# A change to a kernel

A Trainium2 kernel in raw Bass. Each change is traced through the code before it is run; then its result is given, and at the end why.

## The inputs

The reference program's inputs, by name, type and shape:

~~~text
x: float32 [8, 256, 256]
ctx_2048: float32 [8, 77, 512]
mask_BxS2_ik0: int32 [8, 77]
mask_BxS2_if0: int32 [8, 77]
L0_xattn_b: float32 [1]
L0_ffn_gate_w: float32 [256, 8]
L0_ffn_Wg: float32 [8, 256, 704]
L0_ffn_Wu: float32 [8, 256, 704]
L0_ffn_Wd: float32 [8, 704, 256]
L0_ffn_Sg: float32 [256, 352]
L0_ffn_Su: float32 [256, 352]
L0_ffn_Sd: float32 [352, 256]
L1_xattn_W_in: float32 [256, 256]
L1_xattn_b_in: float32 [256]
L1_xattn_g_res: float32 [256]
L1_xattn_g_init: float32 [512]
L1_ffn_gate_w: float32 [32, 256]
L1_ffn_e_bias: float32 [32]
L1_ffn_up_w: float32 [32, 128, 256]
L1_ffn_down_w: float32 [32, 256, 128]
L1_ffn_shared_up_w: float32 [512, 256]
L1_ffn_shared_down_w: float32 [256, 512]
~~~

## The kernel

This version passes the check below. Parts that the changes do not touch are left out, as marked.

~~~python
from contextlib import ExitStack
import numpy as np
import concourse.bass as bass
from concourse import mybir
F32 = mybir.dt.float32
BF16 = mybir.dt.bfloat16
I32 = mybir.dt.int32
U32 = mybir.dt.uint32
ALU = mybir.AluOpType
ACT = mybir.ActivationFunctionType
AX = mybir.AxisListType
P = 128
B, S, D = 8, 256, 256
NT = B * S // P
NG = NT // 4
GB = (0, 4, 8, 12, NT)
NR = len(GB) - 1
KV = 77
NH, DH = 8, 32
E0, I0, IS0 = 8, 704, 352
E1 = 32
NBLK = NT * 2 + E0 - 1
WE = 4 * I0 + 6 * D
WSH = 4 * IS0 + 3 * D
SC = 4
TOPK = 6
RW = 300
RW0, TRASH0 = D + 4, NBLK * P + P
RK, RC, RT6 = D, D + 8, D + 40
NB1 = (B * S * TOPK + E1 * (P - 1)) // P
TRASH = P * P + P
LOW = -3.0e38
EARLY = 12
LATE = NT - EARLY
EPS = 1e-5
RSQ_MAGIC = 1597463007.0
RSQ_SCALE = 64.0 / 9.0
CHAIN = 9
CI = 0
CL = CI + P
CT = CL + 77
CT2 = CT + 77
CIO = CT2 + 512
CTC = CIO + NBLK
CJ = CTC + 2
CTR = CJ + 1
CIM = CTR + P
CLO = CIM + 16
CT6 = CLO + 64
CT0 = CT6 + NT
NC_ = CT0 + NT
def shape_constants():
    c = np.zeros((P, NC_ + RW), np.float32)
    c[:, CI:CI + P] = np.eye(P, dtype=np.float32)
    eps = np.float32(0.001)
    dt = -np.log(-np.expm1(-eps), dtype=np.float32)
    a = np.exp(-dt, dtype=np.float32)
    b = np.exp(-eps, dtype=np.float32)
    j = np.arange(KV)
    gap = j[None, :] - j[:, None]
    low = np.where(gap >= 0, np.float64(a) ** np.maximum(gap, 0), 0.0) * np.float64(b)
    c[:KV, CL:CL + KV] = np.where(low < 1e-37, 0.0, low)
    c[:KV, CT:CT + KV] = gap >= 0
    t = np.arange(S)
    for k in range(2):
        c[:, CT2 + k * S:CT2 + (k + 1) * S] = (np.arange(P)[:, None] + k * P) <= t[None, :]
        c[:, CTC + k] = np.arange(P) + k * P
    c[:, CIO:CIO + NBLK] = np.arange(NBLK)
    c[:, CJ] = np.arange(P)
    c[:, CTR:CTR + P] = np.arange(P)[:, None] < np.arange(P)[None, :]
    c[:, CIM:CIM + 16] = np.arange(16) * P
    e = np.arange(8)
    c[:, CLO:CLO + 64] = (e[None, :] < e[:, None]).reshape(-1)
    c[:, CT0:CT0 + NT] = (np.arange(NT)[None, :] * P + np.arange(P)[:, None]) * 2 + TRASH0
    c[:, CT6:CT6 + NT] = (np.arange(NT)[None, :] * P + np.arange(P)[:, None]) * TOPK + TRASH
    return c
class Queue:
    def __init__(self, sem):
        self.sem, self.count, self.items, self.met = sem, 0, [], {}
    def __call__(self, fn, *after, sig=True):
        for w in after:
            if w is None:
                continue
            sem, value = w
            if self.met.get(sem.name, 0) < value:
                self.met[sem.name] = value
                self.items.append((None, sem, value))
        self.items.append((fn, self.sem if sig else None, 1))
        if sig:
            self.count += 1
        return (self.sem, self.count)
    def wait(self, w):
        sem, value = w
        if self.met.get(sem.name, 0) < value:
            self.met[sem.name] = value
            self.items.append((None, sem, value))
    def dma(self, fn, sem, value, *after):
        self(fn, *after, sig=False)
        self.items[-1] = (fn, sem, 16)
        return (sem, value)
    def begin(self, n):
        self.number, self.outer, self.parts, self.ends = n, self.items, [], []
        self.at = self.count, dict(self.met)
    def part(self, skipped=0):
        self.count, self.met, self.items = self.at[0], dict(self.at[1]), []
        if skipped:
            self.wait((self.sem, self.count))
            self.items.append((lambda e: e.nop(), self.sem, skipped))
            self.count += skipped
    def keep(self, limit):
        self.parts.append((limit, self.items))
        self.ends.append((self.count, self.met))
    def join(self):
        self.items = self.outer + [(self.number, None, self.parts)]
        self.met = {k: min(m.get(k, 0) for c, m in self.ends) for k in self.ends[0][1]}
    def run(self, eng, items):
        for fn, sem, value in items:
            if isinstance(value, list):
                self.choose(eng, fn(), value)
            elif fn is None:
                eng.wait_ge(sem, value)
            else:
                ins = fn(eng)
                if sem is not None:
                    ins.then_inc(sem, value)
    def choose(self, eng, n, parts):
        limit, items = parts[0]
        if len(parts) == 1:
            self.run(eng, items)
            return
        with eng.If(n <= limit):
            self.run(eng, items)
        with eng.Else():
            self.choose(eng, n, parts[1:])
    def issue(self, eng):
        self.run(eng, self.items)
def build(nc, x, ctxt, mask, plT, b0, gate0, w0, w0s, winT, b_in, g_res, g_init, gate1, e_bias, w1, consts, out):
    xd = x.rearrange("b (s p) d -> p (b s) d", p=P)
    od = out.rearrange("b (s p) d -> p (b s) d", p=P)
    DX = nc.dram_tensor("sorted_x", (NBLK * P, RW0), F32).ap()
    DY = nc.dram_tensor("sorted_y", (TRASH0 + B * S * 2, D), F32).ap()
    DS = nc.dram_tensor("patches", (2, KV + 1, B * D), F32).ap()
    DX1 = nc.dram_tensor("rows_in", (P * P + 1, RW), F32).ap()
    DY1 = nc.dram_tensor("rows_out", (TRASH + B * S * TOPK, D), F32).ap()
    with ExitStack() as st:
        def alloc(st, name, shape, dt=F32):
            return st.enter_context(nc.sbuf_tensor(name, shape, dt))
        def sb(name, shape, dt=F32):
            return alloc(st, name, shape, dt)
        def sem(name):
            return st.enter_context(nc.semaphore(name))
        pe, act, dve, pool, sp = (Queue(sem("s_" + n)) for n in ("pe", "act", "dve", "pool", "sp"))
        X = sb("X", [P, NT, D])
        CC = sb("CC", [P, NC_])
        IDB = sb("IDB", [P, P], BF16)
        TRB = sb("TRB", [P, P], BF16)
        ONB = sb("ONB", [P, P], BF16)
        EB = sb("EB", [P, 32])
        B0 = sb("B0", [P, 1])
        G0 = sb("G0", [P, 2, 8])
        G1 = sb("G1", [P, 2, 32])
        GR = sb("GR", [P, 2])
        BNS = sb("BNS", [P, 4, 6])
        MV = sb("MV", [P, NT, 2])
        VE = sb("VE", [P, NT])
        RS = sb("RS", [P, NT])
        RT = sb("RT", [P, NT])
        RI = sb("RI", [P, NT], I32)
        RI2 = sb("RI2", [P, NT], I32)
        R2 = sb("R2", [P, NT])
        XT = sb("XT", [P, 2, 2, P])
        XTR = sb("XTR", [P, 2, 2, P])
        M8 = sb("M8", [P, 8])
        RD = sb("RD", [P, 8])
        PR = sb("PR", [P, 2, NT])
        SLOT = sb("SLOT", [P, 2, NT], U32)
        TAB = sb("TAB", [1, NBLK + 1], I32)
        PB = st.enter_context(nc.psum_tensor("PB", [P, 8, 512], F32))
        s_x = [sem(f"s_x{i}") for i in range(NG)]
        s_in = {n: sem("s_in_" + n) for n in ("cc", "b0", "ctx0", "ctx1", "mask", "pl", "sm", "gi", "bin", "win", "ws", "w5", "w4", "dp")}
        s_w = [sem(f"s_w{i}") for i in range(4)]
        s_w1 = [sem(f"s_w1{i}") for i in range(5)]
        s_row = [sem(f"s_row{i}") for i in range(NR)]
        s_pad = sem("s_pad")
        s_xb = [sem(f"s_xb{i}") for i in range(6)]
        s_yb = [sem(f"s_yb{i}") for i in range(16)]
        s_y6 = [sem(f"s_y6{i}") for i in range(11)]
        s_xs = [sem(f"s_xs{i}") for i in range(3)]
        s_zero, s_spill, s_out = (sem(n) for n in ("s_zero", "s_spill", "s_out"))
        s_sc = [sem(f"s_sc{i}") for i in range(NG)]
        s_ga = [sem(f"s_ga{i}") for i in range(4)]
        ident = CC[:, CI:CI + P]
        one = ExitStack()
        WS = sb("WS", [P, WSH])
        WK = sb("WK", [P, 5152])
        BIG = alloc(one, "BIG", [P, E0, WE])
        ROOM = BIG[:, 5:8, :].rearrange("p e c -> p (e c)")
        CX = ROOM[0:KV, 0:4096].rearrange("k (b d) -> k b d", b=B)
        A = ROOM[:, 4096:8320]
        DPA = ROOM[0:KV + 1, 8320:10368].rearrange("k (b d) -> k b d", b=B)
        SELA = ROOM[0:KV + 1, 10368:12416]
        MB = ROOM[:, 12416:13032]
        SS = WK[:, 0:2 * NH * KV].rearrange("p (a h k) -> p a h k", a=2, h=NH)
        PT = WK[0:KV, 1232:2256]
        OT = WK[:, 2256:2512].rearrange("p (h d) -> p h d", h=NH)
        KB = WK[:, 2512:3744].rearrange("p (b c h k) -> p b c h k", b=2, c=2, h=4)
        VA = WK[0:KV, 3744:4272].rearrange("k (b h d) -> k b h d", b=2, h=NH)
        XN = WK[:, 4272:4784].rearrange("p (a d) -> p a d", a=2)
        MI = WK[:, 0:B * KV].bitcast(I32)
        XNA = BIG[:, 4, 0:NT * RW0].rearrange("p (t d) -> p t d", t=NT)
        PLT = WK[0:KV, 4784:4792]
        PLI = WK[0:KV, 4792:4800].bitcast(I32)
        GI = WK[0:KV, 4800:5056]
        def load(name, k, dst, src, q=sp, *after):
            return q.dma(lambda e: e.dma_start(dst, src), s_in[name], 16 * k, *after)
        t_x = [sp.dma(lambda e: e.dma_start(X[:, 0:4, :], xd[:, 0:4, :]), s_x[0], 16)] + [None] * (NG - 1)
        t_cc = load("cc", 1, CC[:], consts[:, 0:NC_])
        cxd = ctxt.rearrange("b k d -> k b d")
        t_mask = load("mask", 1, MI, mask.rearrange("b k -> (b k)").partition_broadcast(P), act)
        t_b0 = load("b0", 1, B0[:], b0.partition_broadcast(P))
        t_cx = [load("ctx0", 1, CX[:, 0:2, :], cxd[:, 0:2, :], act), load("ctx1", 1, CX[:, 2:B, :], cxd[:, 2:B, :], act)]
        t_pl = load("pl", 1, PLI, plT, act)
        t_gi = load("gi", 1, GI, g_init[0:D].partition_broadcast(KV), act)
        for g in range(1, NG):
            t_x[g] = sp.dma(lambda e, g=g: e.dma_start(X[:, 4 * g:4 * g + 4, :], xd[:, 4 * g:4 * g + 4, :]), s_x[g], 16)
        load("sm", 1, EB[:], e_bias.partition_broadcast(P))
        load("sm", 2, GR[:], g_res)
        load("sm", 3, G0[:], gate0)
        load("sm", 4, G1[:], gate1)
        t_sm = (s_in["sm"], 64)
        t_bin = load("bin", 1, DPA[KV:KV + 1, :, :], b_in.unsqueeze(0).unsqueeze(0).broadcast_to([1, B, D]))
        t_wsh = load("ws", 1, WS[:], w0s)
        t_w = [sp.dma(lambda e, j=j: e.dma_start(BIG[:, j, :], w0[j]), s_w[j], 16) for j in range(4)]
        def whole(steps):
            while True:
                try:
                    next(steps)
                except StopIteration as end:
                    return end.value
        def rsqrt_steps(v, y, *after):
            n, m = v.shape[-1], v.shape[0]
            ri, ri2, rt = RI[0:m, 0:n], RI2[0:m, 0:n], RT[0:m, 0:n]
            t = dve(lambda e: e.tensor_scalar(ri, v.bitcast(I32), 1, None, ALU.logical_shift_right), *after)
            yield 0
            t = dve(lambda e: e.tensor_scalar(ri2, ri, -1.0, RSQ_MAGIC, ALU.mult, ALU.add), t)
            y0 = ri2.bitcast(F32)
            for fn in (lambda e: e.tensor_tensor(rt, y0, y0, ALU.mult),
                       lambda e: e.tensor_tensor(rt, rt, v, ALU.mult),
                       lambda e: e.scalar_tensor_tensor(rt, rt, -10.0 / 3.0, rt, ALU.add, ALU.mult),
                       lambda e: e.scalar_tensor_tensor(y, rt, 5.0, y0, ALU.add, ALU.mult),
                       lambda e: e.scalar_tensor_tensor(rt, y, -0.5 / RSQ_SCALE, y, ALU.mult, ALU.mult),
                       lambda e: e.tensor_tensor(rt, rt, v, ALU.mult),
                       lambda e: e.scalar_tensor_tensor(y, rt, 1.5, y, ALU.add, ALU.mult)):
                yield 0
                t = dve(fn, t)
            return t
        def rsqrt(v, y, *after):
            return whole(rsqrt_steps(v, y, *after))
        t_idb = dve(lambda e: e.tensor_copy(IDB[:], ident), t_cc)
        t_trb = dve(lambda e: e.tensor_copy(TRB[:], CC[:, CTR:CTR + P]), t_cc)
        t_onb = pool(lambda e: e.memset(ONB[:], 1.0))
        t_kb0 = pool(lambda e: e.memset(WK[:, 2512:3744], 0.0))
        t_va0 = pool(lambda e: e.memset(WK[0:KV, 3744:4272], 1.0))
# ... lines 264 to 290 left out
        def first_norm(g):
            for i in range(4 * g, 4 * g + 4):
                dve(lambda e, i=i: e.bn_stats(BNS[:, i % 4, :], X[:, i, :]), t_x[g], *bn[-4:])
            for i in range(4 * g, 4 * g + 4):
                t = dve(lambda e, i=i: e.bn_aggr(MV[:, i, :], BNS[:, i % 4, :]), (dve.sem, dve.count - 3))
# ... lines 296 to 535 left out
        def routing():
# ... lines 537 to 580 left out
            for i in range(NT):
                for k in range(2):
                    pool.dma(lambda e, i=i, k=k: e.indirect_dma_start(
                        out=DX, out_offset=bass.IndirectOffsetOnAxis(ap=SLOT[:, k, i:i + 1], axis=0),
                        in_=XNA[:, i, :], in_offset=None), s_sc[i // 4],
# ... lines 586 to 635 left out
                R[n]["to"] = dve(lambda e: e.tensor_tensor(DEST[:, i:i + 1], DT[:, i % 4, 0:1], DT[:, i % 4, 1:2],
                                                           ALU.add), t, t1)
        def up(n):
            kind, i = items[n]
            if kind == "b":
                if i == 0:
                    for t in (*t_w, Z["tab"]):
                        pe.wait(t)
# ... lines 644 to 681 left out
        def down(n):
# ... lines 683 to 699 left out
            else:
                R[n]["y"] = dve(lambda e: e.tensor_scalar(YS[:, i % 2, :], PB[:, 7, 0:D], DT[:, i % 4, 2:3], None, ALU.mult),
                                R[n]["dn"], r(n - 2, "ys"), Z["pr"], R[n]["w"])
                R[n]["ys"] = pool.dma(lambda e: e.indirect_dma_start(
                    out=DY, out_offset=bass.IndirectOffsetOnAxis(ap=DEST[:, i:i + 1], axis=0),
                    in_=YS[:, i % 2, :], in_offset=None), s_y2[i % 2], 16 * (i // 2 + 1), R[n]["y"], R[n]["to"])
        s_y2 = [sem(f"s_y{i}") for i in range(2)]
# ... lines 707 to 732 left out
        t_clear = (s_pad, 16 * 32)
# ... lines 734 to 761 left out
        XR = sb("XR", [P, NT, RW])
# ... lines 763 to 800 left out
        H3, BK = {}, {}
        def bank(i):
            return (1, 3)[i % 2] if i < GB[1] else 2 + i % 3
# ... lines 804 to 819 left out
        def combine(g):
            a, b = GB[g], GB[g + 1]
# ... lines 822 to 837 left out
        def attend(g):
            a, b = GB[g], GB[g + 1]
# ... lines 840 to 856 left out
                o, k = PB[:, bank(i), D:2 * D], bank(i)
                for c in range(2):
                    pe(lambda e, c=c: e.matmul(o, XP(i)[:, c, :], WIN[:, c, :], start=(c == 0), stop=False),
                       H3[("x", i)], H3["win"], *BK[k])
                t = pe(lambda e: e.matmul(o, SELT[:, i * P:(i + 1) * P], DP[:, i // 2, :], start=False, stop=True),
                       t_dp)
                H3[("m", i)] = t
                t = dve(lambda e: e.tensor_tensor(X[:, i, :], X[:, i, :], o, ALU.add), t)
                BK[k] = (t,)
                return stats(i, t)
            for p in range(a, b, 2):
                two = range(p, min(p + 2, b))
                for i in two:
                    turn(i)
                yield 1
                for i in two:
                    H3["s"] = mul(i)
                    yield i - p
                load_expert(H3["s"])
        def XP(i):
            return (XTW if i % 4 < 2 else XTR)[:, i % 2, :, :]
        def prep(g):
            a, b = GB[g], GB[g + 1]
            H3[("s", g)] = H3["s"]
            t = dve(lambda e: e.tensor_scalar(VE[:, a:b], MV[:, a:b, 1], RSQ_SCALE, RSQ_SCALE * EPS, ALU.mult, ALU.add), H3["s"])
            t = yield from rsqrt_steps(VE[:, a:b], RS[:, a:b], t)
            t = offset(a, b, t)
            load_expert(t)
            yield 1
            for i in range(a, b):
                scaled(i, t, XR[:, i, 0:D])
                yield 0
            yield 1
            def turn(i):
                k, t = turned(i, XR[:, i, 0:D])
                H3[("xt", i)] = act(lambda e: e.activation(XTA[:, :, i * P:(i + 1) * P],
                                                           PB[:, k, 0:D].rearrange("p (c t) -> p c t", c=2), ACT.Copy), t)
                BK[k] = (H3[("xt", i)],)
            def rout(i):
                k = bank(i)
                for c in range(2):
                    t = pe(lambda e, c=c: e.matmul(PB[:, k, 256:288], XTA[:, c, i * P:(i + 1) * P], G1[:, c, :],
                                                   start=(c == 0), stop=(c == 1)), H3[("xt", i)], t_sm, *BK[k])
                H3[("r", g)] = act(lambda e: e.activation(SC_[:, g % 2, i - a, :], PB[:, k, 256:288], ACT.Sigmoid), t,
                                   H3.get(("comb", g - 2)))
                BK[k] = (H3[("r", g)],)
            for step_ in (turn, rout):
                for p in range(a, b, 2):
                    for i in range(p, min(p + 2, b)):
                        step_(i)
                    yield 1
        at_ = [0]
        def room(n, w):
            a = at_[0]
            at_[0] += n * w
            return SCW[:, a:a + n * w].rearrange("p (t e) -> p t e", t=n)
        scb, rep = room(4, 40), room(4, 40)
        mx, sm2 = room(4, 16), room(4, 16)
        gs, gr = room(4, 12), room(4, 12)
        ga, gb = room(4, 8), room(4, 8)
        m8r = room(4, 8)
        smb = room(4, 16).rearrange("p t e -> p (t e)").bitcast(BF16).rearrange("p (t e) -> p t e", t=4)
        cmb, tt = room(4, 32), room(4, 32)
        over = WK[:, 2208:2336].rearrange("p (t e) -> p t e", t=4)
        wide = WK[:, 2048:2176].rearrange("p (e m) -> p e m", e=E1)
        den = room(1, 4).rearrange("p a t -> p (a t)")
        def route_init():
            dve(lambda e: e.memset(SCAN, 0.0))
            for v in (CUR, FREE, EV):
                t = dve(lambda e, v=v: e.memset(v, 0.0))
            t = dve(lambda e: e.memset(EV[:, 0:1], 1.0), t)
            for k in range(4):
                t = dve(lambda e, k=k: e.tensor_scalar(POS[:, 32 * k:32 * k + 32], CC[:, CIO:CIO + 32], float(P),
                                                       float(32 * k * P + 1), ALU.mult, ALU.add), t_cc)
            t = dve(lambda e: e.tensor_scalar(POS, POS, CC[:, CJ:CJ + 1], None, ALU.add), t)
            t = dve(lambda e: e.memset(XR[:, :, RT6:RW], 0.0))
            t = dve(lambda e: e.tensor_copy(XR[:, :, RT6], CC[:, CT6:CT6 + NT]), t)
            H3["ones"] = pool(lambda e: e.memset(ONF, 1.0))
        def route_pads():
            for v in (scb[:, :, 32:40], gs[:, :, 8:12]):
                H3["ri"] = dve(lambda e, v=v: e.memset(v, LOW))
        def route(g):
            a, b = GB[g], GB[g + 1]
            n = b - a
            count = [0]
            def op(fn, *after):
                count[0] += 1
                return dve(fn, *after)
            def pace():
                return int(count[0] % 5 == 0)
            scr = SC_[:, g % 2, 0:n, :]
            scb_, rep_, mx_, sm_, gs_, gr_, ga_, gb_, smb_, cmb_, tt_, over_ = (
                v[:, 0:n, :] for v in (scb, rep, mx, sm2, gs, gr, ga, gb, smb, cmb, tt, over))
            den_ = den[:, 0:n]
            s32 = scb_[:, :, 0:32]
            pair = s32.rearrange("p t (q w) -> p t q w", w=2)
            s4 = s32.rearrange("p t (q f) -> p t q f", f=4)
            mxp = mx_.rearrange("p t (q w) -> p t q w", w=2)
            smp = sm_.rearrange("p t (q w) -> p t q w", w=2)
            t = op(lambda e: e.tensor_tensor(s32, scr, EB[:].unsqueeze(1).broadcast_to([P, n, 32]), ALU.add),
                   H3[("r", g)], t_sm, H3["ri"])
            yield 0
            t1 = op(lambda e: e.tensor_tensor(mx_, pair[:, :, :, 0], pair[:, :, :, 1], ALU.max), t)
            t2 = op(lambda e: e.tensor_tensor(sm_, pair[:, :, :, 0], pair[:, :, :, 1], ALU.add), t)
            yield 0
            t1 = op(lambda e: e.tensor_tensor(ga_, mxp[:, :, :, 0], mxp[:, :, :, 1], ALU.add), t1)
            t2 = op(lambda e: e.tensor_tensor(gb_, smp[:, :, :, 0], smp[:, :, :, 1], ALU.max), t2)
            yield 0
            t = op(lambda e: e.tensor_tensor(gs_[:, :, 0:8], ga_, gb_, ALU.max), t1, t2)
            yield pace()
            def top(src, dst, k, t):
                for i in range(n):
                    t1 = op(lambda e, i=i: e.max(m8r[:, i, :], src[:, i, :]), t)
                yield pace()
                t1 = op(lambda e: e.memset(m8r[:, 0:n, k:8], LOW), t1)
                yield 0
                for i in range(n):
                    t = op(lambda e, i=i: e.match_replace(dst[:, i, :], m8r[:, i, :], src[:, i, :], LOW), t1)
                yield pace()
                return t
            t = yield from top(gs, gr, 4, t)
            t = op(lambda e: e.tensor_tensor(ga_, gs_[:, :, 0:8], gr_[:, :, 0:8], ALU.is_gt), t)
            yield 0
            t = op(lambda e: e.tensor_tensor(s4, s4, bc(ga_, 4), ALU.mult), t)
            yield pace()
            load_expert(t)
            t = yield from top(scb, rep, TOPK, t)
            t = op(lambda e: e.tensor_tensor(smb_, s32, rep_[:, :, 0:32], ALU.is_gt), t)
            H3[("sm", g)] = t
            load_expert(t)
            yield "picked"
            pe(lambda e: e.matmul(PB[:, 5, 0:32 * n], TRB[:], smb_.rearrange("p t e -> p (t e)"), start=True, stop=False,
                                  skip_group_check=True), t, t_trb, t_onb, H3.get("base"))
            for i in range(n):
                t_rk = pe(lambda e, i=i: e.matmul(PB[:, 5, (i + 1) * 32:(n + 1) * 32], ONB[:],
                                                  smb[:, i, :].unsqueeze(1).broadcast_to([P, n - i, 32]), start=False,
                                                  stop=(i == n - 1), skip_group_check=True))
            yield "ranked"
            t = op(lambda e: e.tensor_tensor(cmb_, smb_, scr, ALU.mult), t)
            H3[("comb", g)] = t
            yield 0
            t = op(lambda e: e.tensor_reduce(den_, cmb_, AX.X, ALU.add), t)
            yield 0
            t = op(lambda e: e.tensor_scalar(den_, den_, 1e-20, None, ALU.add), t)
            yield pace()
            t = op(lambda e: e.reciprocal(den_, den_), t)
            yield 0
            t_cb = op(lambda e: e.scalar_tensor_tensor(XR[:, a:b, RC:RC + 32], cmb_, 2.5, bc(den_, 32), ALU.mult,
                                                       ALU.mult), t)
            yield pace()
            loc, tot = PB[:, 5, 0:32 * n].rearrange("p (t e) -> p t e", t=n), PB[:, 5, 32 * n:32 * n + 32]
            n_new, upto = SCAN[:, 0, 16:48], SCAN[:, 1, 16:48]
            def each(v):
                return v.unsqueeze(1).broadcast_to([P, n, 32])
            t = op(lambda e: e.tensor_tensor(OVER, tot, FREE, ALU.subtract), t_rk, H3.get("base"))
            t_ge = op(lambda e: e.tensor_tensor(over_, loc, each(FREE), ALU.is_ge))
            t = op(lambda e: e.tensor_tensor(wide, bc(OVER, 4), CC[:, CIM:CIM + 4].unsqueeze(1).broadcast_to([P, E1, 4]),
                                             ALU.is_gt), t)
            t_lo = op(lambda e: e.tensor_tensor(tt_, loc, each(CUR), ALU.add))
            t_n = t = op(lambda e: e.tensor_reduce(n_new, wide, AX.X, ALU.add), t)
            t_tg = op(lambda e: e.tensor_tensor(T32, tot, FREE, ALU.is_ge))
            for k, (s_, d_) in enumerate(((0, 1), (1, 2), (2, 1), (1, 2), (2, 1))):
                t = op(lambda e, s_=s_, d_=d_, k=k: e.tensor_tensor(
                    SCAN[:, d_, 16:48], SCAN[:, s_, 16:48], SCAN[:, s_, 16 - (1 << k):48 - (1 << k)], ALU.add), t)
                yield 0
            t_up = t
            load_expert(t)
            t = op(lambda e: e.tensor_tensor(NEW, upto, n_new, ALU.subtract), t)
            t_d = op(lambda e: e.tensor_tensor(DELTA, FREE, CUR, ALU.add))
            t = op(lambda e: e.tensor_scalar(NEW, NEW, float(P), EV[:, 0:1], ALU.mult, ALU.add), t)
            t_d = op(lambda e: e.tensor_tensor(DELTA, NEW, DELTA, ALU.subtract), t, t_d)
            yield 0
            t = op(lambda e: e.tensor_tensor(over_, over_, each(DELTA), ALU.mult), t_d, t_ge)
            t = op(lambda e: e.tensor_tensor(tt_, tt_, over_, ALU.add), t, t_lo)
            yield 0
            t = op(lambda e: e.tensor_tensor(tt_, tt_, smb_, ALU.mult), t)
            yield 0
            for i in range(a, b):
                t1 = op(lambda e, i=i: e.max(XR[:, i, RK:RK + 8], tt[:, i - a, :]), t)
            yield 0
            t = op(lambda e: e.tensor_copy(SLOT1[:, a:b, :], XR[:, a:b, RK:RK + 8]), t1)
            for i in range(a, b):
                for j in range(TOPK):
                    pool.dma(lambda e, i=i, j=j: e.indirect_dma_start(
                        out=DX1, out_offset=bass.IndirectOffsetOnAxis(ap=SLOT1[:, i, j:j + 1], axis=0),
                        in_=XR[:, i, :], in_offset=None), s_row[g], 16 * (6 * (i - a) + j + 1), t, t_cb, t_clear)
            load_expert(t)
            yield "slots"
            t = op(lambda e: e.tensor_tensor(T32, T32, DELTA, ALU.mult), t_d, t_tg)
            t1 = op(lambda e: e.tensor_tensor(CUR, CUR, tot, ALU.add))
            t2 = op(lambda e: e.scalar_tensor_tensor(FREE, n_new, float(P), OVER, ALU.mult, ALU.subtract), t_n)
            t = op(lambda e: e.tensor_tensor(CUR, CUR, T32, ALU.add), t, t1)
            yield 0
            t = op(lambda e: e.tensor_scalar(T32, upto, EV[:, 1:2], CC[:, CJ:CJ + 1], ALU.add, ALU.is_le), t, t_up)
            t = op(lambda e: e.tensor_reduce(EV[:, 2:3], T32, AX.X, ALU.add), t)
            t = op(lambda e: e.scalar_tensor_tensor(EV[:, 3:4], EV[:, 2:3], float(E1), EV[:, 2:3], ALU.is_lt, ALU.mult), t)
            t = op(lambda e: e.tensor_tensor(EV[:, 4:5], EV[:, 4:5], EV[:, 3:4], ALU.add), t)
            op(lambda e: e.scalar_tensor_tensor(EV[:, 0:1], upto[:, 31:32], float(P), EV[:, 0:1], ALU.mult, ALU.add))
            H3["base"] = op(lambda e: e.tensor_tensor(EV[:, 1:2], EV[:, 1:2], upto[:, 31:32], ALU.add), t)
            yield 1
        def slot(*gens):
            live = [x for x in gens if x is not None]
            while live:
                for x in list(live):
                    if next(x, 1):
                        live.remove(x)
        for q_ in queues:
            q_.begin(lambda q_=q_: n_of[q_])
        state = list(items), [dict(x_) for x_ in R], list(bn), dict(regs), list(unloaded)
        for n_blocks in BLOCKS:
            items[:] = state[0][:EARLY + n_blocks] + state[0][EARLY + NBLK:]
            R[:] = [dict(x_) for x_ in state[1][:EARLY + n_blocks]] + [dict() for _ in range(LATE)]
            bn[:], unloaded[:] = state[2], state[4]
            LB, N = EARLY + n_blocks - 1, len(items)
            for q_ in queues:
                q_.part((NBLK - n_blocks) * per_block[q_])
            blocks(SPLIT, LB + 2)
            t_ys = [R[LB]["ys"], R[LB - 1]["ys"], R[LB]["y"]]
            for q_ in (act, dve, pool, sp):
                q_.wait(R[LB]["dn"])
            H3.clear()
            BK.clear()
            BK.update({1: (R[LB]["sg"],), 3: (R[LB]["h"],)})
            t_win = load("win", 1, WIN[:], winT, sp)
            for i in range(4):
                gather(i)
            load("dp", 1, R16[0:KV + 1, 0:2048], DS[0], sp)
            load("dp", 2, SELT, DS[1], sp)
            t_dp = (s_in["dp"], 32)
            t_w1s = sp.dma(lambda e: e.dma_start(W1S[:], w1[0:SC].rearrange("c p n -> p c n")), s_w1[4], 16)
            steps = combine(0)
            for n in range(LB + 2, N):
                block_iteration(n)
                if n == LB + 2:
                    down(n - 1)
                    for k in range(2):
                        H3["win"] = dve(lambda e, k=k: e.tensor_scalar(WIN[:, k, :], WIN[:, k, :], GR[:, k:k + 1], None,
                                                                       ALU.mult), t_win, t_sm)
                    route_init()
                elif n < N - 1:
                    slot(steps)
                    down(n - 1)
                    whole(steps)
                    steps = attend(0)
                else:
                    act(lambda e: e.activation(RD[:, 0:1], CC[:, CJ:CJ + 1], ACT.Sigmoid), t_cc, t_att)
                    for k in range(CHAIN):
                        next(steps)
                    down(n - 1)
            block_iteration(N)
            for k in range(GB[1]):
                next(steps)
            down(N - 1)
            last1 = (R[N - 1]["dn"], R[N - 1]["y"])
            for q_ in (act, dve, pool):
                for t in last1:
                    q_.wait(t)
            for q_ in queues:
                q_.keep(n_blocks)
        for q_ in queues:
            q_.join()
        t_ys = ()
        route_pads()
        whole(steps)
        def begin(g, rest):
            a, b = GB[g], GB[g + 1]
            own, ahead = prep(g), None
            for k in range(CHAIN + b - a):
                next(own)
                next(rest, None)
            whole(rest)
            if g + 1 < NR:
                whole(combine(g + 1))
                ahead = attend(g + 1)
                for k in range(CHAIN):
                    next(ahead)
            whole(own)
            if g + 1 < NR:
                for k in range(GB[g + 2] - b + 1):
                    next(ahead)
            return ahead
        ahead = begin(0, iter(()))
        for t in (R[N - 1]["sg"], R[N - 1]["h"], R[N - 1]["hta"], R[N - 1]["xt"], R[N - 1]["y"], *BK[1], *BK[3]):
            pe.wait(t)
        units = [(c, g) for g in range(NR) for c in range(SC)]
        rec = [dict() for _ in units]
        drained = [None] * NR
        group_of = {i: g for g in range(NR) for i in range(GB[g], GB[g + 1])}
        def up1(n):
            c, g = units[n]
            lo, hi = GB[g] * P, GB[g + 1] * P
            b, q, o = n % 2, rec[n], rec[n - 2] if n >= 2 else {}
            for k in range(2):
                q["up"] = pe(lambda e, k=k: e.matmul(PB[:, b, 0:hi - lo], W1S[:, c, k * P:(k + 1) * P],
                                                     XTA[:, k, lo:hi], start=(k == 0), stop=(k == 1)),
                             t_w1s, H3[("xt", GB[g + 1] - 1)], o.get("sg"))
            q["sg"] = act(lambda e: e.activation(SG[:, b, 0:hi - lo], PB[:, b, 0:hi - lo], ACT.Relu), q["up"], o.get("h"))
            q["h"] = act(lambda e: e.activation(HF[:, b, 0:hi - lo], SG[:, b, 0:hi - lo], ACT.Square), q["sg"], o.get("dn"))
        def down1(n):
            c, g = units[n]
            a, m = GB[g], GB[g + 1] - GB[g]
            b, q = n % 2, rec[n]
            for t4 in range(m):
                q["dn"] = pe(lambda e, t4=t4: e.matmul(
                    PB[:, 6 + t4 // 2, (t4 % 2) * D:(t4 % 2 + 1) * D],
                    HF[:, b, t4 * P:(t4 + 1) * P], W1S[:, c, 256:512],
                    start=(c == 0 and t4 % 2 == 0), stop=False, skip_group_check=True),
                    q["h"], drained[g - 1] if g and c == 0 else None)
            if c == SC - 1:
                for t4 in range(m):
                    t = pe(lambda e, t4=t4: e.matmul(PB[:, 6 + t4 // 2, (t4 % 2) * D:(t4 % 2 + 1) * D], ident,
                                                     X[:, a + t4, :], start=False, stop=True, skip_group_check=True),
                           H3[("s", g)])
                drained[g] = act(lambda e: e.activation(
                    X[:, a:a + m, :], PB[:, 6:8, :].rearrange("p a (t d) -> p (a t) d", t=2)[:, 0:m, :], ACT.Copy), t)
        def reach(steps, mark):
            while next(steps) != mark:
                pass
        for g in range(NR):
            u, steps = 3 * g, route(g)
            if ahead is not None:
                next(ahead)
            up1(u)
            reach(steps, "picked")
            if ahead is not None:
                for k in range(2):
                    next(ahead)
            reach(steps, "ranked")
            down1(u)
            reach(steps, "slots")
            if ahead is None:
                whole(steps)
                break
            whole(ahead)
            up1(u + 1)
            up1(u + 2)
            down1(u + 1)
            down1(u + 2)
# ... lines 1195 to 1200 stand in the diff
                down1(n - 1)
            if n == first:
                t = dve(lambda e: e.tensor_scalar(D2, ident, EV[:, 4:5], None, ALU.mult), H3["base"])
                t = pe(lambda e: e.matmul(PB[:, 4, 0:P], ONF, D2, start=True, stop=True), t, H3["ones"], *BK[4])
                t_meta = dve(lambda e: e.tensor_copy(EBK, PB[:, 4, 0:P]), t)
        e4, pack = EBK[0:1, :].rearrange("p (q j) -> p q j", j=4), OVER[0:1, :]
        t = dve(lambda e: e.scalar_tensor_tensor(pack, e4[:, :, 3], float(E1), e4[:, :, 2], ALU.mult, ALU.add), t_meta)
        for j in (1, 0):
            t = dve(lambda e, j=j: e.scalar_tensor_tensor(pack, pack, float(E1), e4[:, :, j], ALU.mult, ALU.add), t)
        t_tabe = dve(lambda e: e.tensor_copy(TABE[:, 0:32], pack), t)
        PAGES = EV[0:1, 5:6].bitcast(I32)
        t_pages = dve(lambda e: e.tensor_copy(PAGES, EV[0:1, 1:2]), H3["base"])
        for q_ in queues:
            read_number(q_, PAGES, t_pages)
        NPR = P // 2
        G = [dict() for _ in range(NPR)]
        MQ, XL_, YT = {}, {}, {}
        packed = {}
        def pr(s, what):
            return G[s].get(what) if 0 <= s < NPR else None
        def fetch1(s):
            a = 2 * s % 12
            XL_[2 * s] = XL_[2 * s + 1] = sp.dma(lambda e: e.dma_start(
                XB[:, a:a + 2, :], DX1[1 + 2 * s * P:1 + (2 * s + 2) * P, :].rearrange("(n p) d -> p n d", p=P)),
                s_xb[s % 6], 16 * (s // 6 + 1), H3[("m", NT - 1)], *[(s_row[g], 16 * 6 * (GB[g + 1] - GB[g])) for g in range(NR)],
                pr(s - 6, "T"), MQ.get((s - 6) // 2))
        def turn1(s):
            for j in range(2):
                for k in range(2):
                    G[s]["T"] = pe(lambda e, j=j, k=k: e.transpose(
                        PB[:, s % 2, (2 * j + k) * P:(2 * j + k + 1) * P], XB[:, (2 * s + j) % 12, k * P:(k + 1) * P],
                        ident), XL_[2 * s + j], pr(s - 2, "xt"), rec[-2 + s % 2]["sg"])
            G[s]["xt"] = act(lambda e: e.activation(XTB[:, s % 3, :, :, :].rearrange("p a k t -> p (a k t)"),
                                                    PB[:, s % 2, :], ACT.Copy), G[s]["T"], pr(s - 3, "U"))
        def meta1(q):
            a, m = 4 * q, q % 2
            xb = XB[:, a % 12:a % 12 + 4, :]
            ready = [XL_[b] for b in range(a, a + 4)]
            t = dve(lambda e: e.tensor_tensor(K8[:, m, :, :], xb[:, :, RK:RK + 8], bc(POS[:, a:a + 4], 8), ALU.is_gt),
                    t_meta, *ready)
            t2 = dve(lambda e: e.tensor_tensor(OH[:, m, :, :], iota(32, 4), bc(EBK[:, a:a + 4], 32), ALU.is_equal))
            t = dve(lambda e: e.tensor_reduce(KK[:, m, :], K8[:, m, :, :], AX.X, ALU.add), t)
            t2 = dve(lambda e: e.tensor_tensor(OH[:, m, :, :], OH[:, m, :, :], xb[:, :, RC:RC + 32], ALU.mult), t2)
            t1 = dve(lambda e: e.tensor_tensor(PT6[:, m, :], xb[:, :, RT6], POS[:, a:a + 4], ALU.max))
            t = dve(lambda e: e.tensor_tensor(DST[:, a:a + 4], PT6[:, m, :], KK[:, m, :], ALU.add), t, t1)
            MQ[q] = dve(lambda e: e.tensor_reduce(WT[:, a:a + 4], OH[:, m, :, :], AX.X, ALU.add), t2)
        def four_experts(queue, q):
            def load_(e):
                packed[queue, q] = e.value_load(TABE[0:1, q:q + 1], min_val=0, max_val=E1 ** 4 - 1)
            queue(load_, t_tabe, *(t_w1e if q == 0 else ()), sig=False)
        def expert(queue, b):
            return (packed[queue, b // 4] >> (5 * (b % 4))) & (E1 - 1)
        def w1e(b, lo, hi):
            return W1E[:, bass.ds(expert(pe, b), 1), lo:hi].rearrange("p e c -> p (e c)")
        def weights2(s):
            for j in range(2):
                G[s]["w", j] = dve(lambda e, j=j: e.tensor_copy(
                    WUP[:, s % 2, j, :], W1E[:, bass.ds(expert(dve, 2 * s + j), 1), 0:256].rearrange("p e c -> p (e c)")),
                    pr(s - 2, "U"))
        def up2(s):
            for j in range(2):
                for k in range(2):
                    G[s]["U"] = pe(lambda e, j=j, k=k: e.matmul(
                        PB[:, 4 + s % 4, j * P:(j + 1) * P], WUP[:, s % 2, j, k * P:(k + 1) * P], XTB[:, s % 3, j, k, :],
                        start=(k == 0), stop=(k == 1)), G[s]["xt"], G[s]["w", j], pr(s - 4, "h"), H3["base"], t_meta,
                        drained[NR - 1] if s % 4 > 1 else None)
        def square2(s):
            u = PB[:, 4 + s % 4, 0:256]
            ht = HT1[:, s % 3, :, :].rearrange("p b c -> p (b c)")
            G[s]["sg"] = act(lambda e: e.activation(ht, u, ACT.Relu), G[s]["U"], pr(s - 3, "D"))
            G[s]["h"] = dve(lambda e: e.tensor_tensor(ht, ht, u, ALU.mult), G[s]["sg"])
        def down2(s):
            for j in range(2):
                b = 2 * s + j
                G[s]["D"] = pe(lambda e, b=b, j=j: e.matmul(PB[:, 2 + s % 2, j * D:(j + 1) * D], HT1[:, s % 3, j, :],
                                                            w1e(b, 256, 512), start=True, stop=True),
                               G[s]["h"], pr(s - 2, "y"), *BK[2], *BK[3])
            for j in range(2):
                b = 2 * s + j
                G[s]["y"] = act(lambda e, b=b, j=j: e.activation(
                    YB[b // 8 % 2][:, b % 8, :], PB[:, 2 + s % 2, j * D:(j + 1) * D], ACT.Copy, scale=WT[:, b:b + 1]),
                    G[s]["D"], YT.get(b - 16), MQ[s // 2], H3[("g", NT - 1)])
            for b in (2 * s, 2 * s + 1):
                YT[b] = pool.dma(lambda e, b=b: e.indirect_dma_start(
                    out=DY1, out_offset=bass.IndirectOffsetOnAxis(ap=DST[:, b:b + 1], axis=0),
                    in_=YB[b // 8 % 2][:, b % 8, :], in_offset=None), s_yb[b % 16], 16 * (b // 16 + 1), G[s]["y"], MQ[s // 2])
        Y6 = ([XTA[:].rearrange("p a t -> p (a t)")[:, 1536 * k:1536 * k + 1536] for k in range(2)]
              + [XR[:].rearrange("p t c -> p (t c)")[:, 1536 * k:1536 * k + 1536] for k in range(3)]
              + [W1E[:].rearrange("p e c -> p (e c)")[:, 1536 * k:1536 * k + 1536] for k in range(6)])
        y6d = DY1[TRASH:TRASH + B * S * TOPK, :].rearrange("(t p k) d -> t p (k d)", p=P, k=TOPK)
        last6, ends = {}, {}
        def place(i):
            return i % 5 if i < 10 else i - 5
        def fetch6(i):
            pages = 6 * GB[group_of[i] + 1] + 31
            last6[("l", i)] = sp.dma(
                lambda e: e.dma_start(Y6[place(i)], y6d[i]), s_y6[place(i)], 16 * (i // 5 + 1 if i < 10 else 1),
                last6.get(i - 5) if i < 10 else G[last_pair[0]]["D"], rec[-1]["up"],
                *([YT[b] for b in range(pages - 15, pages + 1)] if pages < 112 else
                  [YT[2 * last_pair[0] - 14 + k] for k in range(16)]))
        def sum_dve(i):
            y = Y6[place(i)]
            t = dve(lambda e: e.tensor_tensor(y[:, 0:3 * D], y[:, 0:3 * D], y[:, 3 * D:6 * D], ALU.add), last6[("l", i)])
            t = dve(lambda e: e.tensor_tensor(y[:, 0:D], y[:, 0:D], y[:, D:2 * D], ALU.add), t)
            yield
# ... lines 1306 to 1309 left out
        def sum_pe(i):
# ... lines 1311 to 1315 left out
            t = pe(lambda e: e.matmul(o, ident, X[:, i, :], start=False, stop=True), drained[NR - 1])
# ... lines 1317 to 1377 left out
        before = [[dict(x_) for x_ in G]] + [dict(d) for d in shared_state[1:]]
# ... lines 1379 to 1452 left out
~~~

## The check

Each version is built for the chip and then run in the instruction-level simulator with its race detector on. The run must end, and the outputs must be finite and agree with the reference within bounds. A version can fail by a data race, a semaphore race, a deadlock, NaN or inf, wrong values, a read of memory that it has not written, or a refusal by the build. The simulator fills memory that was never written with NaN and refuses most reads of bytes that still belong to an earlier tile.

## Change 1, to the kernel above

~~~diff
--- before.py
+++ after.py
@@ -1195,6 +1195,8 @@
             ahead = begin(g + 1, steps)
         first = 3 * NR - 2
         for n in range(first, len(units) + 1):
+            if n == len(units) - 1:
+                pe.wait((s_row[NR - 1], 16 * 16))
             if n < len(units):
                 up1(n)
             if n > first:
~~~

### Trace

1. The diff has one hunk, in the loop `for n in range(first, len(units) + 1)`. Before `up1(n)`, when `n == len(units) - 1`, it adds `pe.wait((s_row[NR - 1], 16 * 16))`. It touches the PE queue and one DMA semaphore. It adds no buffer, bank, shape or index.

2. Constants. `NT = 8*256/128 = 16`, so `GB = (0, 4, 8, 12, 16)` and `NR = 4`. `units` has 4*4 = 16 entries and `first = 3*4-2 = 10`. The loop runs n = 10..16. At n = 10..14 nothing is added. At n = 15 the wait is appended, then `up1(15)` and `down1(14)`. At n = 16 only `down1(15)` runs. The added wait is `s_row[3] >= 256`.

3. `Queue.wait` records the pair: `if self.met.get(sem.name, 0) < value` holds, as no printed PE line waits on `s_row`, so `(None, sem, 256)` is appended and `eng.wait_ge(sem, value)` is issued. It is a real instruction on PE.

4. Who increments `s_row[3]`? In `route(3)`, `for i in range(a, b)` with i = 12..15 and `for j in range(TOPK)` with j = 0..5 make 24 scatters, each through `pool.dma(..., s_row[g], 16 * (6 * (i - a) + j + 1), t, t_cb, t_clear)`. `Queue.dma` stores an increment of 16, and the value argument is only the token. The first scatter has token 16, the sixteenth (i = 14, j = 3) has 256, and the last (i = 15, j = 5) has 384. The total is 384, so 256 can be reached.

5. Can PE hang on it? `route(3)` is issued at g = 3: `up1(9)`, "picked", "ranked", `down1(9)`, "slots", then `whole(steps)` and `break`. The scatters wait on `t` and `t_cb` from DVE and on `t_clear`. The DVE chain needs `t_rk`, PE matmuls queued before the new wait, and `H3[("r", 3)]`, an ACT step fed by earlier PE work. `up1(15)` and `down1(14)` come after the wait and feed none of these. The lines that increment `s_pad` are left out, but the value 512 is also required by the scatters of `route(0)`, whose printed tokens precede this point. No printed cycle exists.

6. Does the wait open a data hazard? It only delays PE. `up1(15)` writes bank 1 after `o.get("sg")` and `down1(14)` waits on `q["h"]`. Both keep their own waits, and neither reads `DX1`. Values therefore remain unaffected, even if the wait passes early.

7. Is the count 256 met by a definite set of increments? The question is whether scatter 17 to 24 can add before scatters 1 to 16 finish. The scatters share the tokens `t, t_cb, t_clear`; after the first, `met` suppresses even those. Nothing between scatter k and scatter k+1 waits on `s_row[3]`, so all 24 can be in flight together on one semaphore.

8. The Trainium skill's DMA page says that the semaphore counts up to 16 SDMA engines finishing independently, and that with two DMAs in flight sharing a semaphore a threshold can be passed by the later one's early completions. Being issued from one Pool queue does not order their completion. With 24 in flight, 256 can be formed by the first sixteen, or by fifteen of those plus the seventeenth, or by partial increments of many. Different increments can therefore meet this wait.

9. Does the existing code wait on partial totals? `fetch1` waits for `16 * 6 * (GB[g + 1] - GB[g])` = 384 on each `s_row[g]`, which is the whole count and can be met in only one way. `t_sm` is 64 after four loads of 16, and `t_dp` is 32 after two: both full. `s_yb[b % 16]` and `s_y2[i % 2]` use intermediate values, yet `s_y2` has `r(n - 2, "ys")` ahead of the next `y`, so the next increment follows the wait. The new wait has no such ordering: no increment of scatters 17 to 24 depends on PE having passed it.

10. Could the last eight scatters be ordered behind PE another way? The Pool items between scatter 16 and 17 contain nothing, and their operands `SLOT1` and `XR` are complete at `t` and `t_cb`, all before the wait. The ambiguity holds on every schedule as a missing order, although no value depends on it.

11. Forecast: no deadlock, no changed data and no build obstacle appear. What remains is an intermediate threshold, 256 of 384, on a semaphore with 24 mutually unordered DMAs. The race detector is expected to report it as a semaphore race. A pass would need the detector to treat one queue's DMA completions as ordered.

Verdict before the run: it fails with a semaphore race (chance of passing: 13 in 100).

### Result

The version failed with a semaphore race.

~~~text
SemaphoreRace: PE (I-8652) waits for semaphore $135 s_row3 >= 256, which can be met by Pool (I-20865) (incremented it to 16), Pool (I-20868) (incremented it to 32), Pool (I-20871) (incremented it to 48), Pool (I-20874) (incremented it to 64), Pool (I-20877) (incremented it to 80), Pool (I-20880) (incremented it to 96), Pool (I-20883) (incremented it to 112), Pool (I-20886) (incremented it to 128), Pool (I-20889) (incremented it to 144), Pool (I-20892) (incremented it to 160), Pool (I-20895) (incremented it to 176), Pool (I-20898) (incremented it to 192), Pool (I-20901) (incremented it to 208), Pool (I-20904) (incremented it to 224), Pool (I-20907) (incremented it to 240), Pool (I-20910) (incremented it to 256) and also by Pool (I-20889) (incremented it to 144), Pool (I-20892) (incremented it to 160), Pool (I-20895) (incremented it to 176), Pool (I-20898) (incremented it to 192), Pool (I-
~~~

## Trying a fix

Steps 7 to 9 found it. The message's PE wait, s_row3 >= 256, is the added `pe.wait((s_row[NR - 1], 16 * 16))`; its Pool increments are scatters of `route(3)`, 24 in all, totalling 384. The message is cut inside its second set.

~~~diff
--- before.py
+++ after.py
@@ -1197,5 +1197,5 @@
         for n in range(first, len(units) + 1):
             if n == len(units) - 1:
-                pe.wait((s_row[NR - 1], 16 * 16))
+                pe.wait((s_row[NR - 1], 16 * 6 * (GB[NR] - GB[NR - 1])))
             if n < len(units):
                 up1(n)
~~~

The count becomes 16 * 6 * (16 - 12) = 384, the whole total, which only all 24 scatters together can meet; `fetch1` already waits for the same value. PE still waits at the same place before `up1(15)`. The new risk is a deadlock on the last eight scatters, but all 24 are queued earlier and their printed inputs need no later PE work. No memory, bank or space changes, so a pass is likely. Chance of passing: 95 in 100.

The patched version passed the check.

The pass confirms that the full count closes the race and that no deadlock or second fault was hidden; the patched version was not run on a chip. The fault is cured, with more order than the change asked for: `up1(15)` now also waits for the last eight scatters, so their overlap with that unit and the threshold of sixteen are given up.

## Why change 1 failed

The rule comes from the message: two different sets of increments must not be able to meet one wait. An increment that the wait does not count is safe when it is ordered after the wait, or after the increments that the wait counted. Scatters 17 to 24 had neither order. Before the change the only printed wait on this semaphore was `fetch1`'s full count, which leaves no increment uncounted.

On a chip an early pass looks harmless: no printed PE line reads `DX1`, and `fetch1` still demands 384. `fetch6` overwrites `XR` only after `YT` tokens that descend from `fetch1`. Only the checker objects; not run.

The trace in hindsight. The forecast was right. Step 7, joined with the 256 of 384 in step 4, decided it, and both hold. Step 9 is incomplete: it names `s_yb[b % 16]` as an intermediate value and closes only `s_y2`. The printed closure for `s_yb` is `YT.get(b - 16)`, for which ACT waits before the write that the next scatter on that semaphore needs. That orders the later increment after the counted ones. The `s_y2` argument rests on `r`, whose definition is left out, and step 5 notes that the `s_pad` increments are left out. The result settles the doubt in step 11: the checker does not treat these scatters from one Pool queue as ordered by completion. The patched version passed with the full count, which bears out the deadlock argument of step 5 for all 24 scatters.

To carry over. When a change adds a wait on a semaphore shared by several DMAs, compare its value with the sum of all increments that can be in flight; a partial count is sound only if each later increment is ordered after the wait or after the increments that the wait counts.
